# Two causal attentions with experts, then six windowed attention layers

A Trainium2 kernel in raw Bass, and a series of changes to it. Each change is traced through the code, then its result is given.

`pass0` loops over `B` = 8 sequences and stores a token-major sum to `io["sums"]`, while it also fills the feature-major `state` in SBUF. `pass1` runs `DEPTH` = 6 layers over the eight sequences and updates `state` in place, and `pass2` transposes `state` back, adds the stored sums and writes `io["out"]`. Each pass is one block in which the engines run their own loops and meet only through semaphores. `Steps` counts the instructions of one trip under named keys and is primed with one full trip, so that `wait_before` also holds in trip 0; `Ring` hands out the eight PSUM banks in a fixed order, and `full` waits for the tensor engine's fill. `Chain` orders dependent instructions on one engine, and `settle` adds 1 to a semaphore called `passed`.

## The inputs

The reference program's inputs, by name, type and shape:

~~~text
L0_attn_tokens: float32 [8, 512, 128]
L0_attn_wq: float32 [8, 128, 64]
L0_attn_wk: float32 [8, 128, 64]
L0_attn_wv: float32 [8, 128, 64]
L0_attn_wo: float32 [8, 64, 128]
L0_attn_w_lr: float32 [128, 2]
L0_attn_w_target: float32 [128, 128]
L0_attn_w_gates: float32 [128, 8]
L0_attn_rms_w: float32 [128]
L0_ffn_gate_w: float32 [16, 128]
L0_ffn_gate_bias: float32 [16]
L0_ffn_w1: float32 [16, 64, 128]
L0_ffn_w2: float32 [16, 128, 64]
L0_ffn_w3: float32 [16, 64, 128]
L0_ffn_ws1: float32 [64, 128]
L0_ffn_ws2: float32 [128, 64]
L0_ffn_ws3: float32 [64, 128]
L1_attn_Wq: float32 [128, 128]
L1_attn_Wk: float32 [128, 128]
L1_attn_Wv: float32 [128, 128]
L1_attn_Wo: float32 [128, 128]
L1_ffn_Wqkv: float32 [6, 128, 3072]
L1_ffn_q_scale: float32 [6, 64]
L1_ffn_k_scale: float32 [6, 64]
L1_ffn_Wo: float32 [6, 1024, 128]
L1_ffn_ln_g: float32 [6, 128]
L1_ffn_ln_b: float32 [6, 128]
L1_ffn_W1: float32 [6, 128, 682]
L1_ffn_b1: float32 [6, 682]
L1_ffn_W2: float32 [6, 341, 128]
L1_ffn_b2: float32 [6, 128]
~~~

## The kernel

This version passes the check below. Parts that the changes do not touch are left out, as marked.

~~~python
from contextlib import ExitStack
import numpy as np
import concourse.bass as bass
from concourse import mybir
F32 = mybir.dt.float32
BF16 = mybir.dt.bfloat16
ALU = mybir.AluOpType
ACT = mybir.ActivationFunctionType
AX = mybir.AxisListType
P = 128
D = 128
B, N = 8, 512
T = N // P
NEG = -1.0e30
BANKS, BANK = 8, 512
H0, E0 = 8, 64
PAIRS0 = H0 * E0 // P
EXPERTS, INTER, GROUPS, TOPK, TOPG = 16, 64, 4, 4, 2
CH0 = EXPERTS * INTER // P
H1, E1 = 16, 8
HG = 4
DEPTH, HL, EL, WIN = 6, 16, 64, 32
INNER = HL * EL
PAIRSL = INNER // P
DI = int(D * 4 * 2 / 3)
CW = [114, 114, 113]
QK_SCALE = 8.0
TINY = 2.0 ** 24
LN_TINY_HALF = 12.0 * float(np.log(2.0))
class Steps:
    def __init__(self, sem, keys):
        self.sem, self.keys = sem, list(keys)
        self.at = {k: n + 1 for n, k in enumerate(self.keys)}
        self.n = len(self.keys)
        assert len(self.at) == self.n
        self.sent = 0
    def prime(self, eng):
        eng.sem_inc(self.sem, self.n)
    def value(self, it, key):
        return (it + 1) * self.n + self.at[key]
    def before(self, it, key):
        return it * self.n + self.at[key]
    def wait(self, eng, it, key):
        eng.wait_ge(self.sem, self.value(it, key))
    def wait_before(self, eng, it, key):
        eng.wait_ge(self.sem, self.before(it, key))
    def done(self, ins, key):
        assert self.keys[self.sent % self.n] == key, (key, self.keys[self.sent % self.n])
        self.sent += 1
        ins.then_inc(self.sem, 1)
def settle(eng, passed):
    eng.sem_inc(passed, 1)
class Ring:
    def __init__(self, filled, slots, late):
        order = []
        for key, _ in slots:
# ... lines 57 to 62 left out
    def bank(self, key):
        return self.index[key] % BANKS
    def take(self, pe, it, key):
# ... lines 66 to 73 left out
        return self.bank(key)
    def full(self, eng, it, key):
        self.steps.wait(eng, it, key)
        return self.bank(key)
class Chain:
    def __init__(self, eng, sem, n):
        self.eng, self.sem, self.n, self.sent = eng, sem, n, 0
    def link(self, it, ins):
        ins.then_inc(self.sem, 1)
        self.sent += 1
        self.eng.wait_ge(self.sem, it * self.n + self.sent)
    def end(self):
        assert self.sent == self.n, self.sent
        self.sent = 0
def units_of(heads):
    return [(h, i) for h in range(heads) for i in range(T)]
# ... lines 90 to 98 left out
SCORE_HEADS = [(0, 2, 4), (1, 3, 5), (6, 8, 10), (7, 9, 11), (12, 14), (13, 15)]
OUT_HEADS = [(0, 6), (6, 11), (11, 16)]
def order1():
    def project(t):
        return [("qk", t, j) for j in range(4)] + [("v", t, j) for j in range(2)]
    def turn(t):
        return [("t", t, j) for j in range(4)]
    def score(t):
        return [("s", t, g) for g in range(6)]
# ... lines 108 to 110 left out
    def finish(t):
        return [("ot", t, 0), ("ot", t, 1), ("y", t)]
# ... lines 113 to 120 left out
class Shared:
    def __init__(self, nc, ctx):
        def sb(name, shape, dt=F32):
            return ctx.enter_context(nc.sbuf_tensor(name, shape, dt))
# ... lines 125 to 132 left out
        self.psum = [ctx.enter_context(nc.psum_tensor(f"psum{b}", [P, BANK], F32)) for b in range(BANKS)]
def pass0(nc, io, sh, ctx):
    ident, identb, maskc, state, psum = sh.ident, sh.identb, sh.maskc, sh.state, sh.psum
    eps5, epst = sh.eps5, sh.epst
    def sb(name, shape, dt=F32):
        return ctx.enter_context(nc.sbuf_tensor(name, shape, dt))
    def sem(name):
        return ctx.enter_context(nc.semaphore(name))
    def steps(name, keys):
        return Steps(sem(name), keys)
    GR = H0 + EXPERTS
# ... lines 144 to 179 left out
    units = [("a", n) for n in range(len(ua))] + [("b", n) for n in range(len(ub))]
    const_loaded, const_made, x_loaded, stored = sem("const_loaded"), sem("const_made"), sem("x_loaded"), sem("stored")
    measured = steps("measured", ["var", "ms", "var1"])
    normed = steps("normed", ["xn", "tn", "x1n"])
    maxed = steps("maxed", units)
    turned_v = steps("turned_v", [u for u in units if u[1] % 2 == 0])
    o_ready = steps("o_ready", [("a", h) for h in range(H0)] + [("b", h) for h in range(H1)])
    moved = steps("moved", ["tT", "comb", "x1", "sum"])
    gated = steps("gated", range(CH0 + 1))
    rooted = steps("rooted", ["rstd", "rrms", "rstd1"])
    copied = steps("copied", ["xnT", "gr"] + [(a, p) for p in range(PAIRS0) for a in "qk"]
                   + [("v", t) for t in range(T)] + ["ct"] + [("ot", t) for t in range(T)]
                   + ["x1T"] + [(a, g) for g in range(HG) for a in ("q1", "k1")] + ["v1", "ot1"])
    exped = steps("exped", units)
    turned_s = steps("turned_s", [u for u in units if u[1] % 2 == 1])
    silued = steps("silued", range(CH0 + 1))
    link, rlink, passed = sem("link"), sem("rlink"), sem("passed")
    def causal_slots(tag, heads):
        for what, n in causal_order(heads):
            if what == "score":
                yield (tag + "s", n), [(exped, (tag, n))]
            elif what == "turn":
                yield (tag + "pt", n), [(turned_v if n % 2 == 0 else turned_s, (tag, n))]
            elif n % T == 0:
                yield (tag + "o", n // T), [(o_ready, (tag, n // T))]
    slots = [("xt", [(copied, "xnT")]), ("tt", [(moved, "tT")]), ("gr", [(copied, "gr")])]
    slots += [((a, p), [(copied, (a, p))]) for p in range(PAIRS0) for a in "qk"]
    slots += [(("v", t), [(copied, ("v", t))]) for t in range(T)]
    slots += list(causal_slots("a", H0))
    slots += [("ct", [(copied, "ct")])] + [(("ot", t), [(copied, ("ot", t))]) for t in range(T)]
    for c in range(CH0):
        slots += [(("h1", c), [(silued, c)]), (("h3", c), [(gated, c)]), (("cb", c), [(gated, c)])]
    slots += [(("h1", CH0), [(silued, CH0)]), (("h3", CH0), [(gated, CH0)])]
    slots += [("y", [(moved, "x1")]), ("x1t", [(copied, "x1T")])]
    slots += [((a, g), [(copied, (a, g))]) for g in range(HG) for a in ("q1", "k1")]
    slots += [("v1", [(copied, "v1")])]
    slots += list(causal_slots("b", H1))
    slots += [("ot1", [(copied, "ot1")]), ("y1", [(moved, "sum")])]
    late = {(tag + "o", h): (tag + "pt", min(T * h + T, T * heads - 1))
            for tag, heads in (("a", H0), ("b", H1)) for h in range(heads)}
    ring = Ring(sem("filled"), slots, late)
    def chunk(c):
        return P if c < CH0 else INTER
# ... lines 223 to 225 left out
    ALL_LOADED = 16 * (len(loads) + 7)
    ALL_MADE = 9
    with nc.Block() as block:
        @block.sync
        def _(sp):
            for dst, name in loads:
                sp.dma_start(dst[tuple(slice(None) for _ in dst.shape)], io[name]).then_inc(const_loaded, 16)
            sp.dma_start(wgr[:, 0:H0], io["wgates"]).then_inc(const_loaded, 16)
            sp.dma_start(wgr[:, H0:GR], io["wroute"]).then_inc(const_loaded, 16)
            sp.dma_start(gbias[:, :], io["gbias"].partition_broadcast(P)).then_inc(const_loaded, 16)
            sp.dma_start(tie16[:, :, :], io["tie16"].partition_broadcast(P)).then_inc(const_loaded, 16)
            sp.dma_start(tie4[:, :, :], io["tie4"].partition_broadcast(P)).then_inc(const_loaded, 16)
            sp.dma_start(w2[:, 0:CH0, :], io["w2"]).then_inc(const_loaded, 16)
            sp.dma_start(w2[0:INTER, CH0, :], io["ws2"]).then_inc(const_loaded, 16)
            with sp.Fori(0, B) as it:
                moved.wait_before(sp, it, "x1")
                settle(sp, passed)
                sp.dma_start(x[:, :, :], io["x"][bass.ds(it, 1)].rearrange("s (t p) d -> p (s t) d", p=P)
                             ).then_inc(x_loaded, 16)
                moved.wait(sp, it, "sum")
                settle(sp, passed)
                sp.dma_start(io["sums"][bass.ds(it, 1)].rearrange("s (t p) d -> p (s t) d", p=P), sumout[:, :, :]
                             ).then_inc(stored, 16)
            sp.wait_ge(stored, 16 * B)
        @block.gpsimd
        def _(pool):
            for dst, value in ((eps5[:, :], 1e-5), (epst[:, :], float(np.finfo(np.float32).eps)),
                               (sh.lnt[:, :], LN_TINY_HALF), (v[:, :, :, E0:E0 + 1], 1.0),
                               (v1[:, :, :, E1:E1 + 1], 1.0), (state[:, :, :], 0.0)):
                nc.gpsimd.memset(dst, value).then_inc(const_made, 1)
            pool.wait_ge(const_loaded, ALL_LOADED)
            nc.gpsimd.tensor_copy(identb[:, :], ident[:, :]).then_inc(const_made, 1)
            nc.gpsimd.tensor_copy(maskc[:, :], maskc_f[:, :]).then_inc(const_made, 1)
            nc.gpsimd.tensor_copy(sh.maskw[:, :], maskw_f[:, :]).then_inc(const_made, 1)
        @block.tensor
        def _(pe):
# ... lines 262 to 264 left out
            def take(it, key):
                return psum[ring.take(pe, it, key)]
# ... lines 267 to 274 left out
            def causal(it, tag, heads, q_of, k_of, v_of, width):
                for what, n in causal_order(heads):
                    h, i = divmod(n, T)
                    nk = (i + 1) * P
                    if what == "score":
                        ps = take(it, (tag + "s", n))
                        nc.tensor.matmul(ps[:, 0:nk], q_of(h, i), k_of(h, nk), start=True, stop=False)
                        ring.steps.done(nc.tensor.matmul(ps[:, i * P:nk], identb[:, :], maskc[:, :],
                                                         start=False, stop=True), (tag + "s", n))
                    elif what == "turn":
                        exped.wait(pe, it, (tag, n))
                        ps = take(it, (tag + "pt", n))
                        for j in range(i + 1):
                            last = nc.tensor.transpose(ps[:, j * P:(j + 1) * P], prob[:, n % 3, j * P:(j + 1) * P],
                                                       ident[:, :])
                        ring.steps.done(last, (tag + "pt", n))
                    else:
                        if i == 0:
                            take(it, (tag + "o", h))
                        ps = psum[ring.bank((tag + "o", h))]
                        (turned_v if n % 2 == 0 else turned_s).wait(pe, it, (tag, n))
                        for j in range(i + 1):
                            last = nc.tensor.matmul(ps[:, i * width:(i + 1) * width], probT[:, n % 3, j * P:(j + 1) * P],
                                                    v_of(h, j), start=(j == 0), stop=(j == i))
                        if i == T - 1:
                            ring.steps.done(last, (tag + "o", h))
            with pe.Fori(0, B) as it:
# ... lines 302 to 304 left out
                turn4(it, "tt", lambda t: tn[:, t, :])
                copied.wait(pe, it, "xnT")
                moved.wait(pe, it, "tT")
                ps = take(it, "gr")
                for t in range(T):
# ... lines 310 to 317 left out
                for t in range(T):
                    product(it, ("v", t), tT[:, t * P:(t + 1) * P], wv[:, :])
                copied.wait(pe, it, ("v", T - 1))
                causal(it, "a", H0,
                       lambda h, i: qT[64 * (h % 2):64 * (h % 2) + 64, h // 2, i * P:(i + 1) * P],
                       lambda h, nk: kT[64 * (h % 2):64 * (h % 2) + 64, h // 2, 0:nk],
                       lambda h, j: v[:, j, h, :], E0 + 1)
                moved.wait(pe, it, "comb")
                ps = take(it, "ct")
                for t in range(T):
# ... lines 328 to 330 left out
                for t in range(T):
                    turn4(it, ("ot", t), lambda p: o[:, t, p * P:(p + 1) * P])
                copied.wait(pe, it, "ct")
                for c in range(CH0 + 1):
                    m = chunk(c)
# ... lines 336 to 339 left out
                ps = take(it, "y")
                copied.wait(pe, it, ("ot", T - 1))
                gated.wait(pe, it, CH0)
                for t in range(T):
# ... lines 344 to 352 left out
                turn4(it, "x1t", lambda t: x1n[:, t, :])
                copied.wait(pe, it, "x1T")
                for g in range(HG):
                    product(it, ("q1", g), wq1[:, g, :], x1T[:, :])
# ... lines 357 to 361 left out
                ring.steps.done(last, "v1")
                copied.wait(pe, it, "v1")
                causal(it, "b", H1,
                       lambda h, i: qT1[32 * (h % HG):32 * (h % HG) + E1, h // HG, i * P:(i + 1) * P],
# ... lines 366 to 368 left out
                turn4(it, "ot1", lambda t: o1[:, t, :])
                copied.wait(pe, it, "ot1")
                ps = take(it, "y1")
                for t in range(T):
# ... lines 373 to 375 left out
        @block.scalar
        def _(act):
            for s in (rooted, copied, exped, turned_s, silued):
                s.prime(act)
            act.wait_ge(const_loaded, ALL_LOADED)
            act.wait_ge(const_made, ALL_MADE)
            chain = Chain(act, rlink, 3)
            def full(it, key):
                return psum[ring.full(act, it, key)]
            def rsqrt(it, key, out, tmp, src, scale, eps):
                chain.link(it, nc.scalar.activation(tmp, src, ACT.Ln, bias=eps[:, 0:1], scale=scale))
                rooted.done(nc.scalar.activation(out, tmp, ACT.Exp, scale=-0.5), key)
            def copy(it, key, dst, src=None, scale=1.0):
                ps = full(it, key)
                copied.done(nc.scalar.activation(dst, ps[:, :] if src is None else src(ps), ACT.Copy, scale=scale),
                            key if key not in names else names[key])
            names = {"xt": "xnT", "x1t": "x1T"}
            def causal(it, tag, heads):
                us = units_of(heads)
                for n in range(len(us) + 2):
                    if n < len(us):
                        nk = (us[n][1] + 1) * P
                        maxed.wait(act, it, (tag, n))
                        exped.done(nc.scalar.activation(prob[:, n % 3, 0:nk], full(it, (tag + "s", n))[:, 0:nk], ACT.Exp,
                                                        bias=negmax[:, n % 4:n % 4 + 1]), (tag, n))
                    if n >= 2 and n % 2 == 1:
                        nk = (us[n - 2][1] + 1) * P
                        turned_s.done(nc.scalar.copy(probT[:, (n - 2) % 3, 0:nk],
                                                     full(it, (tag + "pt", n - 2))[:, 0:nk]), (tag, n - 2))
            with act.Fori(0, B) as it:
                measured.wait(act, it, "var")
                rsqrt(it, "rstd", rstd[:, :], lnv[:, :], mv[:, :, 1], 1.0, eps5)
                measured.wait(act, it, "ms")
                rsqrt(it, "rrms", rrms[:, :], lnm[:, :], ms[:, :], 1.0 / D, epst)
                copy(it, "xt", xnT[:, :])
# ... lines 411 to 423 left out
                for c in range(CH0 + 1):
                    m = chunk(c)
                    if c >= 2:
                        gated.wait(act, it, c - 2)
                    silued.done(nc.scalar.activation(act1[0:m, c % 2, :], full(it, ("h1", c))[0:m, :], ACT.Silu), c)
                measured.wait(act, it, "var1")
                rsqrt(it, "rstd1", rstd[:, :], lnv[:, :], mv[:, :, 1], 1.0, eps5)
                copy(it, "x1t", x1T[:, :])
# ... lines 432 to 440 left out
        def _(dve):
# ... lines 442 to 446 left out
            V = nc.vector
            def full(it, key):
                return psum[ring.full(dve, it, key)]
            def moments(it, src, key):
                for t in range(T):
                    last = V.bn_stats(stats[:, t, :], src[:, t, :])
                chain.link(it, last)
                settle(dve, passed)
                for t in range(T):
                    last = V.bn_aggr(mv[:, t, :], stats[:, t, :])
                measured.done(last, key)
            def normalize(it, dst, src, key, root, norm):
                measured.wait(dve, it, key)
                rooted.wait(dve, it, root)
                for t in range(T):
                    last = V.tensor_scalar(dst[:, t, :], src[:, t, :], mv[:, t, 0:1], rstd[:, t:t + 1],
                                           ALU.subtract, ALU.mult)
                normed.done(last, norm)
                normed.wait(dve, it, norm)
# ... lines 466 to 474 left out
            def route(it):
                copied.wait(dve, it, "gr")
                chain.link(it, V.tensor_scalar(sig[:, :, :], egr[:, :, :], 1.0, None, ALU.add))
                chain.link(it, V.reciprocal(sig[:, :, :], sig[:, :, :]))
# ... lines 479 to 494 left out
            def causal(it, tag, heads, width, out, gate):
                us = units_of(heads)
                for n in range(len(us) + 4):
                    if n >= 7 and n % T == 3:
                        h = (n - 7) // T
                        e = width - 1
                        ps = full(it, (tag + "o", h))[:, 0:T * width].rearrange("p (t e) -> p t e", t=T)
                        r = rsum[:, h % 2, :]
                        chain.link(it, V.reciprocal(r, ps[:, :, e]))
                        if gate:
                            r = rgate[:, h % 2, :]
                            chain.link(it, V.tensor_tensor(r, rsum[:, h % 2, :], sig[:, :, h], ALU.mult))
                        o_ready.done(V.tensor_tensor(out[:, :, h * e:(h + 1) * e], ps[:, :, 0:e],
                                                     r.unsqueeze(2).to_broadcast([P, T, e]), ALU.mult), (tag, h))
                    if n < len(us):
                        nk = (us[n][1] + 1) * P
                        maxed.done(V.tensor_reduce(negmax[:, n % 4:n % 4 + 1], full(it, (tag + "s", n))[:, 0:nk],
                                                   AX.X, ALU.max, negate=True), (tag, n))
                    if n >= 2 and n % 2 == 0 and n - 2 < len(us):
                        nk = (us[n - 2][1] + 1) * P
                        turned_v.done(V.tensor_copy(probT[:, (n - 2) % 3, 0:nk],
                                                    full(it, (tag + "pt", n - 2))[:, 0:nk]), (tag, n - 2))
                    if gate and n == 4:
                        route(it)
            with dve.Fori(0, B) as it:
# ... lines 520 to 533 left out
                for c in range(CH0 + 1):
                    m = chunk(c)
                    silued.wait(dve, it, c)
                    ps = full(it, ("h3", c))
                    if c < CH0:
                        chain.link(it, V.tensor_tensor(prod[:, c % 2, :], ps[:, :], act1[:, c % 2, :], ALU.mult))
                        gated.done(V.tensor_tensor(hT[:, c, :], full(it, ("cb", c))[:, :], prod[:, c % 2, :], ALU.mult), c)
                    else:
                        gated.done(V.tensor_tensor(hT[0:m, c, :], ps[0:m, :], act1[0:m, c % 2, :], ALU.mult), c)
                moved.done(V.tensor_tensor(x1[:, :, :], full(it, "y")[:, :].rearrange("p (t d) -> p t d", t=T), x[:, :, :],
                                           ALU.add), "x1")
                moved.wait(dve, it, "x1")
                moments(it, x1, "var1")
                normalize(it, x1n, x1, "var1", "rstd1", "x1n")
                copied.wait(dve, it, "x1T")
                V.tensor_copy(state[0:D // 2, bass.ds(it, 1), 0:N].rearrange("p s n -> p (s n)"), x1T[0:D // 2, :])
                V.tensor_copy(state[D // 2:D, bass.ds(it, 1), 1:N + 1].rearrange("p s n -> p (s n)"), x1T[D // 2:D, :])
                causal(it, "b", H1, E1 + 1, o1, False)
                ps = full(it, "y1")
                dve.wait_ge(stored, it * 16)
                moved.done(V.tensor_tensor(sumout[:, :, :], ps[:, :].rearrange("p (t d) -> p t d", t=T), x1[:, :, :],
                                           ALU.add), "sum")
                chain.end()
def pass1(nc, io, sh, ctx):
    ident, identb, maskw, state, psum = sh.ident, sh.identb, sh.maskw, sh.state, sh.psum
    def sb(name, shape, dt=F32):
        return ctx.enter_context(nc.sbuf_tensor(name, shape, dt))
    def sem(name):
        return ctx.enter_context(nc.semaphore(name))
    def steps(name, keys):
        return Steps(sem(name), keys)
    WK = WIN + P
    wqkv, wol = sb("wqkv", [P, 3 * INNER]), sb("wol", [P, PAIRSL, D])
# ... lines 567 to 616 left out
    ocopied = steps("ocopied", [(t, j) for t in range(T) for j in range(2)])
    gelued = steps("gelued", range(3))
    link, rlink, passed = sem("linkl"), sem("rlinkl"), sem("passedl")
    def readers(key):
        kind, at = key[0], key[1:]
        if kind == "qk":
            return [(squared, at)]
        if kind == "v":
            return [(vcopied, at)]
        if kind == "t":
            return [(tcopied, at)]
        if kind == "s":
            return [(exped, at)]
        if kind == "pt":
            return [(turned_s if at[1] % 2 else turned_v, at)]
        if kind == "pp":
            return [(turned_s, (at[0], "pp"))]
        if kind == "o":
            return [(o_ready, at)]
        if kind == "ot":
            return [(ocopied, at)]
        if kind == "y":
            return [(mid, at[0])]
        if kind == "xt":
            return [(ffn, "x2")]
        if kind == "xn":
            return [(ffn, "x2T")]
        if kind == "gate":
            return [(gelued, at[0])]
        if kind == "up":
            return [(hidden, at[0])]
        return [(left, "state")]
    ring = Ring(sem("filledl"), [(key, readers(key)) for key in order], {})
    def keys0(t):
        return (t * P - WIN, 0) if t else (0, WIN)
    with nc.Block() as block:
        @block.sync
        def _(sp):
            sp.dma_start(rot[:, :, :, :], io["rot"]).then_inc(rot_loaded, 16)
            with sp.Fori(0, DEPTH) as l:
                it = l * B
                one = bass.ds(l, 1)
                ring.steps.wait_before(sp, it, ("v", T - 1, 1))
                settle(sp, passed)
                sp.dma_start(wqkv[:, :], io["wqkv"][one].rearrange("l p n -> p (l n)")).then_inc(qkv_loaded, 16)
                parts.wait_before(sp, it, pieces[-1])
                settle(sp, passed)
                sp.wait_ge(scaled, l * 4)
                settle(sp, passed)
                sp.dma_start(qks[:, 0, :], io["qs"][one].to_broadcast([P, EL])).then_inc(qkv_loaded, 16)
                sp.dma_start(qks[:, 1, :], io["ks"][one].to_broadcast([P, EL])).then_inc(qkv_loaded, 16)
                ring.steps.wait_before(sp, it, ("y", T - 1))
                settle(sp, passed)
                sp.dma_start(wol[:, :, :], io["wol"][one].rearrange("l (c p) d -> p (l c) d", p=P)).then_inc(o_loaded, 16)
                left.wait_before(sp, it, "state")
                settle(sp, passed)
                sp.dma_start(w1l[:, :], io["w1l"][one].rearrange("l p n -> p (l n)")).then_inc(ffn_loaded, 16)
                for dst, name in ((lng, "lng"), (lnb, "lnb"), (b2l, "b2l")):
                    sp.dma_start(dst[:, :], io[name][one].rearrange("l p -> p l")).then_inc(ffn_loaded, 16)
                at = 0
                for c, m in enumerate(CW):
                    sp.dma_start(w2l[0:m, c, :], io["w2l"][one][:, at:at + m, :].rearrange("l p d -> p (l d)")
                                 ).then_inc(ffn_loaded, 16)
                    for a in range(2):
                        sp.dma_start(b1l[0:m, a, c:c + 1], io["b1l"][one][:, a * DI + at:a * DI + at + m]
                                     .rearrange("l p -> p l")).then_inc(ffn_loaded, 16)
                    at += m
        FFN_LOADS = 4 + 3 * 3
        @block.gpsimd
        def _(pool):
            for s in (fetched, summed_rot, rotated):
                s.prime(pool)
            nc.gpsimd.memset(vl[:, :, :, EL:EL + 1], 1.0).then_inc(made, 1)
            nc.gpsimd.memset(xm[:, :], 0.0).then_inc(made, 1)
            pool.wait_ge(rot_loaded, 16)
            with pool.Fori(0, DEPTH) as l:
                pool.wait_ge(qkv_loaded, l * 48 + 48)
                parts.wait_before(pool, l * B, pieces[-1])
                for a in range(2):
                    scale = qks[:, a, :].rearrange("p (two c) -> p two c", two=2)
                    for b, own in ((2 * a, scale), (2 * a + 1, scale[:, ::-1, :])):
                        nc.gpsimd.tensor_tensor(
                            rots[:, b, :, :].rearrange("p t (two c) -> p t two c", two=2),
                            rot[:, b, :, :].rearrange("p t (two c) -> p t two c", two=2),
                            own.unsqueeze(1).to_broadcast([P, T, 2, EL // 2]), ALU.mult).then_inc(scaled, 1)
                with pool.Fori(0, B) as s:
                    it = l * B + s
                    mid.wait_before(pool, it, T - 1)
                    fetched.done(nc.gpsimd.tensor_copy(xw[:, :], state[:, bass.ds(s, 1), :].rearrange("p s n -> p (s n)")), "xw")
                    for t in range(T):
                        for j in range(4):
                            parts.wait(pool, it, (t, j))
                            summed_rot.done(nc.gpsimd.tensor_tensor(cosd[:, t % 2, j, :], cosd[:, t % 2, j, :],
                                                                    sind[:, t % 2, j, :], ALU.add), (t, j))
                        rooted.wait(pool, it, t)
                        for j in range(4):
                            if t:
                                ring.steps.wait(pool, it, ("t", t - 1, j))
                            else:
                                ring.steps.wait_before(pool, it, ("t", T - 1, j))
                            summed_rot.wait(pool, it, (t, j))
                            rotated.done(nc.gpsimd.tensor_tensor(
                                qk[:, j, :].rearrange("p (h c) -> p h c", c=EL),
                                cosd[:, t % 2, j, :].rearrange("p (h c) -> p h c", c=EL),
                                rn[:, t % 2, 8 * j:8 * j + 8].unsqueeze(2).to_broadcast([P, 8, EL]), ALU.mult), (t, j))
# ... lines 722 to 816 left out
        def _(act):
            for s in (squared, vcopied, rooted, tcopied, exped, turned_s, ocopied, gelued):
                s.prime(act)
            act.wait_ge(made, 2)
            chain = Chain(act, rlink, T + 1)
            def read(it, key):
                kind, at = key[0], key[1:]
                t = at[0] if at else 0
                if kind in ("up", "y2", "y", "o", "xn") or (kind == "pt" and at[1] % 2 == 0):
                    return
                ps = psum[ring.full(act, it, key)]
                if kind == "qk":
                    parts.wait(act, it, at)
                    n = 4 * t + at[1]
                    if n >= 2:
                        summed.wait(act, it, pieces[n - 2])
                    else:
                        summed.wait_before(act, it, pieces[n - 2])
                    squared.done(nc.scalar.activation(sq[:, n % 2, :], ps[:, :], ACT.Square), at)
                elif kind == "v":
                    vcopied.done(nc.scalar.copy(vl[:, t, 8 * at[1]:8 * at[1] + 8, 0:EL],
                                                ps[:, :].rearrange("p (h c) -> p h c", c=EL)), at)
                    if at[1] == 1:
                        clamped.wait(act, it, t)
                        chain.link(it, nc.scalar.activation(lns[:, :], ssc[:, t % 2, :], ACT.Ln))
                        rooted.done(nc.scalar.activation(rn[:, t % 2, :], lns[:, :], ACT.Exp, scale=-0.5,
                                                         bias=sh.lnt[:, 0:1]), t)
                elif kind == "t":
                    src = ps[:, :].rearrange("p (c n) -> p c n", n=P)
                    dst = qTl[:, t % 2, 4 * at[1]:4 * at[1] + 4, :] if at[1] < 2 else \
                        kTl[:, 4 * at[1] - 8:4 * at[1] - 4, t * P:(t + 1) * P]
                    tcopied.done(nc.scalar.copy(dst, src), at)
                elif kind == "s":
                    maxed.wait(act, it, at)
                    _, c0 = keys0(t)
                    for n, h in enumerate(SCORE_HEADS[at[1]]):
                        col = 3 * at[1] + n - (at[1] == 5)
                        last = nc.scalar.activation(probl[:, t % 2, h, c0:WK], ps[:, n * WK + c0:(n + 1) * WK], ACT.Exp,
                                                    bias=negmaxl[:, t % 2, col:col + 1])
                    exped.done(last, at)
                elif kind == "pt":
                    turned_s.done(nc.scalar.copy(pT[:, 4 * at[1]:4 * at[1] + 4, :], ps[:, :].rearrange("p (h n) -> p h n", n=P)), at)
                elif kind == "pp":
                    turned_s.done(nc.scalar.copy(pP[P - WIN:P, :, :], ps[0:WIN, :].rearrange("p (h n) -> p h n", n=WIN)), (t, "pp"))
                elif kind == "ot":
                    ocopied.done(nc.scalar.copy(oTl[:, t % 2, 4 * at[1]:4 * at[1] + 4, :],
                                                ps[:, :].rearrange("p (c n) -> p c n", n=P)), at)
                elif kind == "xt":
                    ffn.wait(act, it, "var")
                    chain.link(it, nc.scalar.activation(lnv[:, :], mv[:, :, 1], ACT.Ln, bias=sh.eps5[:, 0:1]))
                    rooted.done(nc.scalar.activation(rstd[:, :], lnv[:, :], ACT.Exp, scale=-0.5), "ffn")
                elif kind == "gate":
                    if t == 2:
                        hidden.wait(act, it, 0)
                    m = CW[t]
                    gelued.done(nc.scalar.activation(gel[0:m, t % 2, :], ps[0:m, :], ACT.Gelu, bias=b1l[0:m, 1, t:t + 1]), t)
            with act.Fori(0, DEPTH) as l:
                with act.Fori(0, B) as s:
                    it = l * B + s
                    for key in order:
                        if key == ("gate", 0):
                            act.wait_ge(ffn_loaded, (l + 1) * (16 * FFN_LOADS))
                        read(it, key)
                    chain.end()
        @block.vector
        def _(dve):
            for s in (parts, summed, clamped, maxed, turned_v, o_ready, mid, ffn, hidden, left):
                s.prime(dve)
            dve.wait_ge(made, 2)
            V = nc.vector
            chain = Chain(dve, link, LINKS1)
            HALF = D // 2
            def unshift(ins_of, it_rows=((0, HALF, 0), (HALF, D, 1))):
                for a, b, d in it_rows:
                    last = ins_of(a, b, d)
                return last
            def sum_squares(it, piece):
                squared.wait(dve, it, piece)
                j = piece[1]
                summed.done(V.tensor_reduce(ss[:, 8 * j:8 * j + 8], sq[:, j % 2, :].rearrange("p (h c) -> p h c", c=EL),
                                            AX.X, ALU.add), piece)
            def read(it, s, key):
                kind, at = key[0], key[1:]
                t = at[0] if at else 0
                if kind == "v" and at[1] == 0:
                    sum_squares(it, (t, 3))
                    summed.wait(dve, it, (t, 3))
                    clamped.done(V.tensor_scalar(ssc[:, t % 2, :], ss[:, :], 1e-24, TINY, ALU.max, ALU.mult), t)
                if kind in ("v", "t", "pp", "ot", "gate") or (kind == "pt" and at[1] % 2):
                    return
                ps = psum[ring.full(dve, it, key)]
                if kind == "qk":
                    j = at[1]
                    if t >= 2:
# ... lines 911 to 913 left out
                    table = 2 * (j // 2)
                    heads = ps[:, :].rearrange("p (h two c) -> p h two c", two=2, c=EL // 2)
                    by_head = lambda a: a.rearrange("p (h c) -> p h c", c=EL)
                    wide = lambda a: a.unsqueeze(1).to_broadcast([P, 8, EL])
                    V.tensor_tensor(by_head(cosd[:, t % 2, j, :]), by_head(ps[:, :]), wide(rots[:, table, t, :]), ALU.mult)
                    halves = lambda a: a.rearrange("p h (two c) -> p h two c", two=2)
                    parts.done(V.tensor_tensor(halves(by_head(sind[:, t % 2, j, :])), heads[:, :, ::-1, :],
                                               halves(wide(rots[:, table + 1, t, :])), ALU.mult), at)
                    if j:
                        sum_squares(it, (t, j - 1))
                elif kind == "s":
                    _, c0 = keys0(t)
                    nh = len(SCORE_HEADS[at[1]])
                    col = 3 * at[1] - (at[1] == 5)
                    blocks = ps[:, 0:nh * WK].rearrange("p (h k) -> p h k", k=WK)
                    maxed.done(V.tensor_reduce(negmaxl[:, t % 2, col:col + nh], blocks[:, :, c0:WK], AX.X, ALU.max, negate=True), at)
                elif kind == "pt":
                    turned_v.done(V.tensor_copy(pT[:, 4 * at[1]:4 * at[1] + 4, :], ps[:, :].rearrange("p (h n) -> p h n", n=P)), at)
                elif kind == "o":
# ... lines 933 to 936 left out
                    o_ready.done(V.tensor_tensor(on[:, t % 2, a * EL:b * EL].rearrange("p (h c) -> p h c", c=EL),
                                                 blocks[:, :, 0:EL],
                                                 rs[:, t % 2, a:b].unsqueeze(2).to_broadcast([P, b - a, EL]), ALU.mult), at)
                elif kind == "y":
                    last = unshift(lambda a, b, d: V.tensor_tensor(xm[a:b, t * P + d:(t + 1) * P + d], ps[a:b, 0:P],
                                                                   xw[a:b, t * P + d:(t + 1) * P + d], ALU.add))
                    mid.done(last, t)
                elif kind == "xt":
                    for c in range(T):
                        last = V.bn_stats(stats[:, c, :], ps[:, c * P:(c + 1) * P])
                    chain.link(it, last)
                    settle(dve, passed)
                    for c in range(T):
                        last = V.bn_aggr(mv[:, c, :], stats[:, c, :])
                    ffn.done(last, "var")
                    ffn.wait(dve, it, "var")
                    rooted.wait(dve, it, "ffn")
                    for c in range(T):
                        last = V.tensor_scalar(x2[:, c, :], ps[:, c * P:(c + 1) * P], mv[:, c, 0:1], rstd[:, c:c + 1],
                                               ALU.subtract, ALU.mult)
                    ffn.done(last, "x2")
                elif kind == "xn":
                    ffn.done(V.tensor_scalar(x2T[:, :], ps[:, :], lng[:, 0:1], lnb[:, 0:1], ALU.mult, ALU.add), "x2T")
                elif kind == "up":
                    m = CW[t]
                    gelued.wait(dve, it, t)
                    hidden.done(V.scalar_tensor_tensor(out=hf[0:m, t, :], in0=ps[0:m, :], scalar=b1l[0:m, 0, t:t + 1],
                                                       in1=gel[0:m, t % 2, :], op0=ALU.add, op1=ALU.mult), t)
                else:
                    last = unshift(lambda a, b, d: V.scalar_tensor_tensor(
                        out=state[a:b, bass.ds(s, 1), d:N + d].rearrange("p s n -> p (s n)"), in0=ps[a:b, :],
                        scalar=b2l[a:b, 0:1], in1=xm[a:b, d:N + d], op0=ALU.add, op1=ALU.add))
                    left.done(last, "state")
            with dve.Fori(0, DEPTH) as l:
                with dve.Fori(0, B) as s:
                    it = l * B + s
                    dve.wait_ge(scaled, l * 4 + 4)
                    for key in order:
                        if key == ("xn",):
                            dve.wait_ge(ffn_loaded, (l + 1) * (16 * FFN_LOADS))
                        read(it, s, key)
                    chain.end()
def pass2(nc, io, sh, ctx):
    ident, state, psum = sh.ident, sh.state, sh.psum
    def sb(name, shape, dt=F32):
        return ctx.enter_context(nc.sbuf_tensor(name, shape, dt))
    def sem(name):
        return ctx.enter_context(nc.semaphore(name))
    xf, sums, out = sb("xf", [P, N]), sb("sums_in", [P, T, D]), sb("outs", [P, T, D])
    straight, turned, added, loaded, stored, passed = (sem(n) for n in ("straight", "turned", "added", "loaded",
                                                                         "stored2", "passed2"))
    tokens = "s (t p) d -> p (s t) d"
    with nc.Block() as block:
        @block.sync
        def _(sp):
            with sp.Fori(0, B) as s:
                sp.wait_ge(added, s)
                settle(sp, passed)
                sp.dma_start(sums[:, :, :], io["sums"][bass.ds(s, 1)].rearrange(tokens, p=P)).then_inc(loaded, 16)
                sp.wait_ge(added, s + 1)
                settle(sp, passed)
                sp.dma_start(io["out"][bass.ds(s, 1)].rearrange(tokens, p=P), out[:, :, :]).then_inc(stored, 16)
            sp.wait_ge(stored, 16 * B)
        @block.scalar
        def _(act):
            with act.Fori(0, B) as s:
                act.wait_ge(turned, s)
                one = bass.ds(s, 1)
                nc.scalar.copy(xf[0:D // 2, :], state[0:D // 2, one, 0:N].rearrange("p s n -> p (s n)"))
                nc.scalar.copy(xf[D // 2:D, :], state[D // 2:D, one, 1:N + 1].rearrange("p s n -> p (s n)")
                               ).then_inc(straight, 1)
        @block.tensor
        def _(pe):
            with pe.Fori(0, B) as s:
                pe.wait_ge(straight, s + 1)
                pe.wait_ge(added, s)
                for t in range(T):
                    last = nc.tensor.transpose(psum[0][:, t * P:(t + 1) * P], xf[:, t * P:(t + 1) * P], ident[:, :])
                last.then_inc(turned, 1)
        @block.vector
        def _(dve):
            with dve.Fori(0, B) as s:
                dve.wait_ge(turned, s + 1)
                dve.wait_ge(loaded, s * 16 + 16)
                dve.wait_ge(stored, s * 16)
                nc.vector.tensor_tensor(out[:, :, :], psum[0][:, :].rearrange("p (t d) -> p t d", t=T), sums[:, :, :],
                                        ALU.add).then_inc(added, 1)
LINKS0 = 59
LINKS1 = 13
def build(nc, io):
    with ExitStack() as ctx:
# ... lines 1028 to 1055 left out
def kernel(**inputs):
# ... lines 1057 to 1089 left out
    io = {k[3:]: nc.dram_tensor(k, v.shape, mybir.dt.from_np(v.dtype), kind="ExternalInput").ap()
          for k, v in arrays.items()}
    io["out"] = nc.dram_tensor("out", (B, N, D), F32, kind="ExternalOutput").ap()
    io["sums"] = nc.dram_tensor("sums", (B, N, D), F32, kind="Internal").ap()
# ... lines 1094 to 1097 left out
~~~

## The check

Each version is built for the chip and then run in the instruction-level simulator with its race detector on. The run must end, and the outputs must be finite and agree with the reference within bounds. A version can fail by a data race (a PSUM bank conflict among them), a semaphore race, a deadlock, NaN or inf, wrong values, a read of memory that it has not written, or a refusal by the build. The simulator fills memory that was never written with NaN and refuses most reads of bytes that still belong to an earlier tile.

## Change 1, to the kernel above

~~~diff
--- before.py
+++ after.py
@@ -237,6 +237,7 @@
             sp.dma_start(tie4[:, :, :], io["tie4"].partition_broadcast(P)).then_inc(const_loaded, 16)
             sp.dma_start(w2[:, 0:CH0, :], io["w2"]).then_inc(const_loaded, 16)
             sp.dma_start(w2[0:INTER, CH0, :], io["ws2"]).then_inc(const_loaded, 16)
+            sp.sem_inc(stored, 16)
             with sp.Fori(0, B) as it:
                 moved.wait_before(sp, it, "x1")
                 settle(sp, passed)
@@ -246,7 +247,7 @@
                 settle(sp, passed)
                 sp.dma_start(io["sums"][bass.ds(it, 1)].rearrange("s (t p) d -> p (s t) d", p=P), sumout[:, :, :]
                              ).then_inc(stored, 16)
-            sp.wait_ge(stored, 16 * B)
+            sp.wait_ge(stored, 16 * B + 16)
         @block.gpsimd
         def _(pool):
             for dst, value in ((eps5[:, :], 1e-5), (epst[:, :], float(np.finfo(np.float32).eps)),
@@ -550,7 +551,7 @@
                 V.tensor_copy(state[D // 2:D, bass.ds(it, 1), 1:N + 1].rearrange("p s n -> p (s n)"), x1T[D // 2:D, :])
                 causal(it, "b", H1, E1 + 1, o1, False)
                 ps = full(it, "y1")
-                dve.wait_ge(stored, it * 16)
+                dve.wait_ge(stored, it * 16 + 16)
                 moved.done(V.tensor_tensor(sumout[:, :, :], ps[:, :].rearrange("p (t d) -> p t d", t=T), x1[:, :, :],
                                            ALU.add), "sum")
                 chain.end()
@@ -661,7 +662,7 @@
                 sp.dma_start(wqkv[:, :], io["wqkv"][one].rearrange("l p n -> p (l n)")).then_inc(qkv_loaded, 16)
                 parts.wait_before(sp, it, pieces[-1])
                 settle(sp, passed)
-                sp.wait_ge(scaled, l * 4)
+                sp.wait_ge(scaled, l * 4 + 4)
                 settle(sp, passed)
                 sp.dma_start(qks[:, 0, :], io["qs"][one].to_broadcast([P, EL])).then_inc(qkv_loaded, 16)
                 sp.dma_start(qks[:, 1, :], io["ks"][one].to_broadcast([P, EL])).then_inc(qkv_loaded, 16)
@@ -686,6 +687,7 @@
         def _(pool):
             for s in (fetched, summed_rot, rotated):
                 s.prime(pool)
+            pool.sem_inc(scaled, 4)
             nc.gpsimd.memset(vl[:, :, :, EL:EL + 1], 1.0).then_inc(made, 1)
             nc.gpsimd.memset(xm[:, :], 0.0).then_inc(made, 1)
             pool.wait_ge(rot_loaded, 16)
@@ -970,7 +972,7 @@
             with dve.Fori(0, DEPTH) as l:
                 with dve.Fori(0, B) as s:
                     it = l * B + s
-                    dve.wait_ge(scaled, l * 4 + 4)
+                    dve.wait_ge(scaled, l * 4 + 8)
                     for key in order:
                         if key == ("xn",):
                             dve.wait_ge(ffn_loaded, (l + 1) * (16 * FFN_LOADS))
@@ -1007,18 +1009,20 @@
                                ).then_inc(straight, 1)
         @block.tensor
         def _(pe):
+            pe.sem_inc(turned, 1)
             with pe.Fori(0, B) as s:
                 pe.wait_ge(straight, s + 1)
-                pe.wait_ge(added, s)
+                pe.wait_ge(added, s + 1)
                 for t in range(T):
                     last = nc.tensor.transpose(psum[0][:, t * P:(t + 1) * P], xf[:, t * P:(t + 1) * P], ident[:, :])
                 last.then_inc(turned, 1)
         @block.vector
         def _(dve):
+            dve.sem_inc(added, 1)
             with dve.Fori(0, B) as s:
-                dve.wait_ge(turned, s + 1)
+                dve.wait_ge(turned, s + 2)
                 dve.wait_ge(loaded, s * 16 + 16)
-                dve.wait_ge(stored, s * 16)
+                dve.wait_ge(stored, s * 16 + 16)
                 nc.vector.tensor_tensor(out[:, :, :], psum[0][:, :].rearrange("p (t d) -> p t d", t=T), sums[:, :, :],
                                         ALU.add).then_inc(added, 1)
 LINKS0 = 59
~~~

The change adds initial increments to `stored` in `pass0`, `scaled` in `pass1` and `turned` and `added` in `pass2`, and raises a number of the waits on these and on `pass2`'s `stored`. Two things are to be checked: whether `pass2`'s scalar wait on `turned` keeps `xf` unwritten until the previous transposes have read it, and whether `pass2`'s sync waits on `added` keep each store behind its add into `out`.

`pe.sem_inc(turned, 1)` puts `turned` at 1 and each trip's last transpose adds 1, so it stands at s + 1 once trips 0 to s - 1 have been transposed. Scalar still runs `act.wait_ge(turned, s)`. In trip 1 that asks for 1, which the initial increment alone supplies. Without that increment the value could come only from trip 0's transposes, which wait on `straight` from trip 0's copies. Now trip 1's copy into `xf[0:D // 2, :]` is ordered neither behind trip 0's write of the same rows nor behind the transposes that read them: a data race on `xf`.

`dve.sem_inc(added, 1)` likewise opens `sp.wait_ge(added, s + 1)` in trip 0, so the store can read `out` before any add. This second fault is met later. Scalar's engine queue takes eight instructions, so trip 1's copy enters right behind trip 0's two. The store follows a load of `sums` on sync.

Verdict: it fails with a data race.

Result: the version failed with a data race.

~~~text
RaceCondition: Single-core race (core 0)
WRITE(xf) without proper synchronization with prior op WRITE(xf) which is Activation instruction #8041, but this WRITE is only synchronized with Activation instructions through #8040.
Prior Instruction I-6542 : ACT TensorCopy out=[dt.float32@xf_set:[[512, 64], [1, 512]]] in=[dt.float32@state_set:R[Activation_tmp_6547][[4104, 64], [1, 512]]] 
Current Instruction I-6542 : ACT TensorCopy out=[dt.float32@xf_set:[[512, 64], [1, 512]]] in=[dt.float32@state_set:R[Activation_tmp_6547][[4104, 64], [1, 512]]] 
~~~

## Change 2, to the kernel above

~~~diff
--- before.py
+++ after.py
@@ -237,6 +237,7 @@
             sp.dma_start(tie4[:, :, :], io["tie4"].partition_broadcast(P)).then_inc(const_loaded, 16)
             sp.dma_start(w2[:, 0:CH0, :], io["w2"]).then_inc(const_loaded, 16)
             sp.dma_start(w2[0:INTER, CH0, :], io["ws2"]).then_inc(const_loaded, 16)
+            sp.sem_inc(stored, 16)
             with sp.Fori(0, B) as it:
                 moved.wait_before(sp, it, "x1")
                 settle(sp, passed)
@@ -246,7 +247,7 @@
                 settle(sp, passed)
                 sp.dma_start(io["sums"][bass.ds(it, 1)].rearrange("s (t p) d -> p (s t) d", p=P), sumout[:, :, :]
                              ).then_inc(stored, 16)
-            sp.wait_ge(stored, 16 * B)
+            sp.wait_ge(stored, 16 * B + 16)
         @block.gpsimd
         def _(pool):
             for dst, value in ((eps5[:, :], 1e-5), (epst[:, :], float(np.finfo(np.float32).eps)),
@@ -550,7 +551,7 @@
                 V.tensor_copy(state[D // 2:D, bass.ds(it, 1), 1:N + 1].rearrange("p s n -> p (s n)"), x1T[D // 2:D, :])
                 causal(it, "b", H1, E1 + 1, o1, False)
                 ps = full(it, "y1")
-                dve.wait_ge(stored, it * 16)
+                dve.wait_ge(stored, it * 16 + 16)
                 moved.done(V.tensor_tensor(sumout[:, :, :], ps[:, :].rearrange("p (t d) -> p t d", t=T), x1[:, :, :],
                                            ALU.add), "sum")
                 chain.end()
@@ -661,7 +662,7 @@
                 sp.dma_start(wqkv[:, :], io["wqkv"][one].rearrange("l p n -> p (l n)")).then_inc(qkv_loaded, 16)
                 parts.wait_before(sp, it, pieces[-1])
                 settle(sp, passed)
-                sp.wait_ge(scaled, l * 4)
+                sp.wait_ge(scaled, l * 4 + 4)
                 settle(sp, passed)
                 sp.dma_start(qks[:, 0, :], io["qs"][one].to_broadcast([P, EL])).then_inc(qkv_loaded, 16)
                 sp.dma_start(qks[:, 1, :], io["ks"][one].to_broadcast([P, EL])).then_inc(qkv_loaded, 16)
@@ -686,6 +687,7 @@
         def _(pool):
             for s in (fetched, summed_rot, rotated):
                 s.prime(pool)
+            pool.sem_inc(scaled, 4)
             nc.gpsimd.memset(vl[:, :, :, EL:EL + 1], 1.0).then_inc(made, 1)
             nc.gpsimd.memset(xm[:, :], 0.0).then_inc(made, 1)
             pool.wait_ge(rot_loaded, 16)
@@ -970,7 +972,7 @@
             with dve.Fori(0, DEPTH) as l:
                 with dve.Fori(0, B) as s:
                     it = l * B + s
-                    dve.wait_ge(scaled, l * 4 + 4)
+                    dve.wait_ge(scaled, l * 4 + 8)
                     for key in order:
                         if key == ("xn",):
                             dve.wait_ge(ffn_loaded, (l + 1) * (16 * FFN_LOADS))
@@ -1000,25 +1002,27 @@
         @block.scalar
         def _(act):
             with act.Fori(0, B) as s:
-                act.wait_ge(turned, s)
+                act.wait_ge(turned, s + 1)
                 one = bass.ds(s, 1)
                 nc.scalar.copy(xf[0:D // 2, :], state[0:D // 2, one, 0:N].rearrange("p s n -> p (s n)"))
                 nc.scalar.copy(xf[D // 2:D, :], state[D // 2:D, one, 1:N + 1].rearrange("p s n -> p (s n)")
                                ).then_inc(straight, 1)
         @block.tensor
         def _(pe):
+            pe.sem_inc(turned, 1)
             with pe.Fori(0, B) as s:
                 pe.wait_ge(straight, s + 1)
-                pe.wait_ge(added, s)
+                pe.wait_ge(added, s + 1)
                 for t in range(T):
                     last = nc.tensor.transpose(psum[0][:, t * P:(t + 1) * P], xf[:, t * P:(t + 1) * P], ident[:, :])
                 last.then_inc(turned, 1)
         @block.vector
         def _(dve):
+            dve.sem_inc(added, 1)
             with dve.Fori(0, B) as s:
-                dve.wait_ge(turned, s + 1)
+                dve.wait_ge(turned, s + 2)
                 dve.wait_ge(loaded, s * 16 + 16)
-                dve.wait_ge(stored, s * 16)
+                dve.wait_ge(stored, s * 16 + 16)
                 nc.vector.tensor_tensor(out[:, :, :], psum[0][:, :].rearrange("p (t d) -> p t d", t=T), sums[:, :, :],
                                         ALU.add).then_inc(added, 1)
 LINKS0 = 59
~~~

The change starts `pass0`'s `stored`, `pass1`'s `scaled` and `pass2`'s `turned` and `added` one step higher and raises waits on them, `pass2`'s scalar wait on `turned` and vector wait on `stored` included. Two things are to be checked: whether `pass2`'s sync block stores `out` only after the same iteration's add has written it, and whether the scalar copies overwrite `xf` only after the previous transposes have finished.

`dve.sem_inc(added, 1)` puts `added` at 1 before the loop, and add s leaves it at s + 2. Sync's waits still ask for s before the load and `sp.wait_ge(added, s + 1)` before the store. In trip 0 the store asks for 1, which is there already. The vector add of trip 0 waits on `dve.wait_ge(stored, s * 16 + 16)`, which is 16. `pass2`'s `stored` starts at 0 and only the stores raise it, so the add needs trip 0's store to have completed. The order is store 0, then add 0. That add is the first writer of `out`, so the store reads bytes that `pass2` has never written.

The scalar side holds. `turned` starts at 1, trip s's transposes leave it at s + 2, and `act.wait_ge(turned, s + 1)` therefore waits for trip s - 1's transposes before `xf` is overwritten.

The check refuses the first store's read of `out`. On the chip each later store would carry the previous trip's add.

Verdict: it reads memory that it has not written, or goes out of bounds.

Result: the version read memory that it had not written, or went out of bounds.

~~~text
RuntimeError: Attempt to read data for sbuf tensor outs (id: 124) accessed memory that's potentially conflicting with
  - wqkv (line 561, 
~~~

## Change 3, to the kernel above

~~~diff
--- before.py
+++ after.py
@@ -237,6 +237,7 @@
             sp.dma_start(tie4[:, :, :], io["tie4"].partition_broadcast(P)).then_inc(const_loaded, 16)
             sp.dma_start(w2[:, 0:CH0, :], io["w2"]).then_inc(const_loaded, 16)
             sp.dma_start(w2[0:INTER, CH0, :], io["ws2"]).then_inc(const_loaded, 16)
+            sp.sem_inc(stored, 16)
             with sp.Fori(0, B) as it:
                 moved.wait_before(sp, it, "x1")
                 settle(sp, passed)
@@ -246,7 +247,7 @@
                 settle(sp, passed)
                 sp.dma_start(io["sums"][bass.ds(it, 1)].rearrange("s (t p) d -> p (s t) d", p=P), sumout[:, :, :]
                              ).then_inc(stored, 16)
-            sp.wait_ge(stored, 16 * B)
+            sp.wait_ge(stored, 16 * B + 16)
         @block.gpsimd
         def _(pool):
             for dst, value in ((eps5[:, :], 1e-5), (epst[:, :], float(np.finfo(np.float32).eps)),
@@ -550,7 +551,7 @@
                 V.tensor_copy(state[D // 2:D, bass.ds(it, 1), 1:N + 1].rearrange("p s n -> p (s n)"), x1T[D // 2:D, :])
                 causal(it, "b", H1, E1 + 1, o1, False)
                 ps = full(it, "y1")
-                dve.wait_ge(stored, it * 16)
+                dve.wait_ge(stored, it * 16 + 16)
                 moved.done(V.tensor_tensor(sumout[:, :, :], ps[:, :].rearrange("p (t d) -> p t d", t=T), x1[:, :, :],
                                            ALU.add), "sum")
                 chain.end()
@@ -661,7 +662,7 @@
                 sp.dma_start(wqkv[:, :], io["wqkv"][one].rearrange("l p n -> p (l n)")).then_inc(qkv_loaded, 16)
                 parts.wait_before(sp, it, pieces[-1])
                 settle(sp, passed)
-                sp.wait_ge(scaled, l * 4)
+                sp.wait_ge(scaled, l * 4 + 4)
                 settle(sp, passed)
                 sp.dma_start(qks[:, 0, :], io["qs"][one].to_broadcast([P, EL])).then_inc(qkv_loaded, 16)
                 sp.dma_start(qks[:, 1, :], io["ks"][one].to_broadcast([P, EL])).then_inc(qkv_loaded, 16)
@@ -686,6 +687,7 @@
         def _(pool):
             for s in (fetched, summed_rot, rotated):
                 s.prime(pool)
+            pool.sem_inc(scaled, 4)
             nc.gpsimd.memset(vl[:, :, :, EL:EL + 1], 1.0).then_inc(made, 1)
             nc.gpsimd.memset(xm[:, :], 0.0).then_inc(made, 1)
             pool.wait_ge(rot_loaded, 16)
@@ -970,7 +972,7 @@
             with dve.Fori(0, DEPTH) as l:
                 with dve.Fori(0, B) as s:
                     it = l * B + s
-                    dve.wait_ge(scaled, l * 4 + 4)
+                    dve.wait_ge(scaled, l * 4 + 8)
                     for key in order:
                         if key == ("xn",):
                             dve.wait_ge(ffn_loaded, (l + 1) * (16 * FFN_LOADS))
@@ -989,14 +991,15 @@
     with nc.Block() as block:
         @block.sync
         def _(sp):
+            sp.sem_inc(stored, 16)
             with sp.Fori(0, B) as s:
-                sp.wait_ge(added, s)
+                sp.wait_ge(added, s + 1)
                 settle(sp, passed)
                 sp.dma_start(sums[:, :, :], io["sums"][bass.ds(s, 1)].rearrange(tokens, p=P)).then_inc(loaded, 16)
-                sp.wait_ge(added, s + 1)
+                sp.wait_ge(added, s + 2)
                 settle(sp, passed)
                 sp.dma_start(io["out"][bass.ds(s, 1)].rearrange(tokens, p=P), out[:, :, :]).then_inc(stored, 16)
-            sp.wait_ge(stored, 16 * B)
+            sp.wait_ge(stored, 16 * B + 16)
         @block.scalar
         def _(act):
             with act.Fori(0, B) as s:
@@ -1007,18 +1010,20 @@
                                ).then_inc(straight, 1)
         @block.tensor
         def _(pe):
+            pe.sem_inc(turned, 1)
             with pe.Fori(0, B) as s:
                 pe.wait_ge(straight, s + 1)
-                pe.wait_ge(added, s)
+                pe.wait_ge(added, s + 1)
                 for t in range(T):
                     last = nc.tensor.transpose(psum[0][:, t * P:(t + 1) * P], xf[:, t * P:(t + 1) * P], ident[:, :])
                 last.then_inc(turned, 1)
         @block.vector
         def _(dve):
+            dve.sem_inc(added, 1)
             with dve.Fori(0, B) as s:
-                dve.wait_ge(turned, s + 1)
+                dve.wait_ge(turned, s + 2)
                 dve.wait_ge(loaded, s * 16 + 16)
-                dve.wait_ge(stored, s * 16)
+                dve.wait_ge(stored, s * 16 + 16)
                 nc.vector.tensor_tensor(out[:, :, :], psum[0][:, :].rearrange("p (t d) -> p t d", t=T), sums[:, :, :],
                                         ALU.add).then_inc(added, 1)
 LINKS0 = 59
~~~

The change gives `stored` in `pass0` and `pass2`, `scaled`, `turned` and `added` an initial increment and raises waits on them, those of `pass2`'s sync block included. Two things are to be checked: whether `pass2`'s sync waits on `added` order the load of `sums` and the store of `out` around each add, and whether `pass2`'s scalar wait on `turned` orders the copies into `xf` after the previous transposes.

In `pass2`, `added` starts at 1 and add s leaves it at s + 2. `sp.wait_ge(added, s + 1)` holds the load until add s - 1 has read `sums`, and `sp.wait_ge(added, s + 2)` holds the store until add s has written `out`. `sp.sem_inc(stored, 16)` matches `dve.wait_ge(stored, s * 16 + 16)`, so add s follows store s - 1. The sync waits order both transfers.

`turned` also starts at 1, from `pe.sem_inc(turned, 1)`, and trip s's last transpose leaves it at s + 2. Vector was raised to `s + 2`, but scalar keeps `act.wait_ge(turned, s)`. Trip s then needs only the transposes up to trip s - 2. In trip 1 it asks for 1, which no transpose has to supply.

Scalar therefore goes from trip 0's two copies straight to `nc.scalar.copy(xf[0:D // 2, :], ...)` of trip 1. No semaphore places this write behind trip 0's write of the same half of `xf`, or behind the transposes that read it. That is a data race on `xf`.

Verdict: it fails with a data race.

Result: the version failed with a data race.

~~~text
RaceCondition: Single-core race (core 0)
WRITE(xf) without proper synchronization with prior op WRITE(xf) which is Activation instruction #8041, but this WRITE is only synchronized with Activation instructions through #8040.
Prior Instruction I-6545 : ACT TensorCopy out=[dt.float32@xf_set:[[512, 64], [1, 512]]] in=[dt.float32@state_set:R[Activation_tmp_6550][[4104, 64], [1, 512]]] 
Current Instruction I-6545 : ACT TensorCopy out=[dt.float32@xf_set:[[512, 64], [1, 512]]] in=[dt.float32@state_set:R[Activation_tmp_6550][[4104, 64], [1, 512]]] 
~~~

## Change 4, to the kernel above

~~~diff
--- before.py
+++ after.py
@@ -945,7 +945,6 @@
                     for c in range(T):
                         last = V.bn_stats(stats[:, c, :], ps[:, c * P:(c + 1) * P])
                     chain.link(it, last)
-                    settle(dve, passed)
                     for c in range(T):
                         last = V.bn_aggr(mv[:, c, :], stats[:, c, :])
                     ffn.done(last, "var")
@@ -983,18 +982,15 @@
     def sem(name):
         return ctx.enter_context(nc.semaphore(name))
     xf, sums, out = sb("xf", [P, N]), sb("sums_in", [P, T, D]), sb("outs", [P, T, D])
-    straight, turned, added, loaded, stored, passed = (sem(n) for n in ("straight", "turned", "added", "loaded",
-                                                                         "stored2", "passed2"))
+    straight, turned, added, loaded, stored = (sem(n) for n in ("straight", "turned", "added", "loaded", "stored2"))
     tokens = "s (t p) d -> p (s t) d"
     with nc.Block() as block:
         @block.sync
         def _(sp):
             with sp.Fori(0, B) as s:
                 sp.wait_ge(added, s)
-                settle(sp, passed)
                 sp.dma_start(sums[:, :, :], io["sums"][bass.ds(s, 1)].rearrange(tokens, p=P)).then_inc(loaded, 16)
                 sp.wait_ge(added, s + 1)
-                settle(sp, passed)
                 sp.dma_start(io["out"][bass.ds(s, 1)].rearrange(tokens, p=P), out[:, :, :]).then_inc(stored, 16)
             sp.wait_ge(stored, 16 * B)
         @block.scalar
~~~

The change removes the `settle` call between `bn_stats` and `bn_aggr` in `pass1`, both `settle` calls in `pass2`'s sync loop, and `pass2`'s `passed` semaphore. Two things are to be checked: whether `bn_aggr` reads `stats` only after every `bn_stats` has finished, and whether each `dma_start` in `pass2` is ordered behind the vector add that its wait on `added` names.

`chain.link(it, last)` hangs an increment on the fourth `bn_stats` and then runs `self.eng.wait_ge(self.sem, it * self.n + self.sent)` on vector itself. The increment fires when that instruction completes, and vector's queue is strict FIFO, so the three earlier `bn_stats` are ahead of it and the four `bn_aggr` stand behind the wait. `settle` only does `eng.sem_inc(passed, 1)`; it contains no wait. The order on `stats` lies in the link, and the link count per trip stays at 13.

In `pass2`, add s takes `added` to s + 1. The load waits for s, so add s - 1 has finished with `sums`; the store waits for s + 1, so add s has written `out`. The Trainium skill, "DMA: Bandwidth & Descriptors", says that a semaphore wait happens on the issuing sequencer before dispatch, so each `dma_start` is held by the wait in front of it. Vector closes the other direction with `loaded` at `s * 16 + 16` and `stored` at `s * 16`. No wait in `pass2`, and none in the printed lines of `pass1`, names `passed`, so dropping its increments removes no edge.

Verdict: it passes the check.

Result: the version passed the check.

## Change 5, to the kernel above

~~~diff
--- before.py
+++ after.py
@@ -184,7 +184,7 @@
     maxed = steps("maxed", units)
     turned_v = steps("turned_v", [u for u in units if u[1] % 2 == 0])
     o_ready = steps("o_ready", [("a", h) for h in range(H0)] + [("b", h) for h in range(H1)])
-    moved = steps("moved", ["tT", "comb", "x1", "sum"])
+    moved = steps("moved", ["tT", "comb", "x1", "state", "sum"])
     gated = steps("gated", range(CH0 + 1))
     rooted = steps("rooted", ["rstd", "rrms", "rstd1"])
     copied = steps("copied", ["xnT", "gr"] + [(a, p) for p in range(PAIRS0) for a in "qk"]
@@ -210,7 +210,7 @@
     for c in range(CH0):
         slots += [(("h1", c), [(silued, c)]), (("h3", c), [(gated, c)]), (("cb", c), [(gated, c)])]
     slots += [(("h1", CH0), [(silued, CH0)]), (("h3", CH0), [(gated, CH0)])]
-    slots += [("y", [(moved, "x1")]), ("x1t", [(copied, "x1T")])]
+    slots += [("y", [(moved, "x1")]), ("x1t", [(copied, "x1T"), (moved, "state")])]
     slots += [((a, g), [(copied, (a, g))]) for g in range(HG) for a in ("q1", "k1")]
     slots += [("v1", [(copied, "v1")])]
     slots += list(causal_slots("b", H1))
@@ -545,9 +545,10 @@
                 moved.wait(dve, it, "x1")
                 moments(it, x1, "var1")
                 normalize(it, x1n, x1, "var1", "rstd1", "x1n")
-                copied.wait(dve, it, "x1T")
-                V.tensor_copy(state[0:D // 2, bass.ds(it, 1), 0:N].rearrange("p s n -> p (s n)"), x1T[0:D // 2, :])
-                V.tensor_copy(state[D // 2:D, bass.ds(it, 1), 1:N + 1].rearrange("p s n -> p (s n)"), x1T[D // 2:D, :])
+                ps = full(it, "x1t")
+                V.tensor_copy(state[0:D // 2, bass.ds(it, 1), 0:N].rearrange("p s n -> p (s n)"), ps[0:D // 2, :])
+                moved.done(V.tensor_copy(state[D // 2:D, bass.ds(it, 1), 1:N + 1].rearrange("p s n -> p (s n)"),
+                                         ps[D // 2:D, :]), "state")
                 causal(it, "b", H1, E1 + 1, o1, False)
                 ps = full(it, "y1")
                 dve.wait_ge(stored, it * 16)
@@ -620,7 +621,7 @@
     def readers(key):
         kind, at = key[0], key[1:]
         if kind == "qk":
-            return [(squared, at)]
+            return [(parts, at), (squared, at)]
         if kind == "v":
             return [(vcopied, at)]
         if kind == "t":
@@ -826,7 +827,6 @@
                     return
                 ps = psum[ring.full(act, it, key)]
                 if kind == "qk":
-                    parts.wait(act, it, at)
                     n = 4 * t + at[1]
                     if n >= 2:
                         summed.wait(act, it, pieces[n - 2])
@@ -890,18 +890,9 @@
                 for a, b, d in it_rows:
                     last = ins_of(a, b, d)
                 return last
-            def sum_squares(it, piece):
-                squared.wait(dve, it, piece)
-                j = piece[1]
-                summed.done(V.tensor_reduce(ss[:, 8 * j:8 * j + 8], sq[:, j % 2, :].rearrange("p (h c) -> p h c", c=EL),
-                                            AX.X, ALU.add), piece)
             def read(it, s, key):
                 kind, at = key[0], key[1:]
                 t = at[0] if at else 0
-                if kind == "v" and at[1] == 0:
-                    sum_squares(it, (t, 3))
-                    summed.wait(dve, it, (t, 3))
-                    clamped.done(V.tensor_scalar(ssc[:, t % 2, :], ss[:, :], 1e-24, TINY, ALU.max, ALU.mult), t)
                 if kind in ("v", "t", "pp", "ot", "gate") or (kind == "pt" and at[1] % 2):
                     return
                 ps = psum[ring.full(dve, it, key)]
@@ -919,8 +910,11 @@
                     halves = lambda a: a.rearrange("p h (two c) -> p h two c", two=2)
                     parts.done(V.tensor_tensor(halves(by_head(sind[:, t % 2, j, :])), heads[:, :, ::-1, :],
                                                halves(wide(rots[:, table + 1, t, :])), ALU.mult), at)
-                    if j:
-                        sum_squares(it, (t, j - 1))
+                    squared.wait(dve, it, at)
+                    summed.done(V.tensor_reduce(ss[:, 8 * j:8 * j + 8], by_head(sq[:, j % 2, :]), AX.X, ALU.add), at)
+                    if j == 3:
+                        summed.wait(dve, it, at)
+                        clamped.done(V.tensor_scalar(ssc[:, t % 2, :], ss[:, :], 1e-24, TINY, ALU.max, ALU.mult), t)
                 elif kind == "s":
                     _, c0 = keys0(t)
                     nh = len(SCORE_HEADS[at[1]])
~~~

The change makes vector fill `state` from the `x1t` bank, drops scalar's wait on `parts`, sums each `sq` piece in its own `qk` step, and adds `state` and `parts` as ring readers. Two things are to be checked: whether the ring refills `x1t` and `qk` banks only after both engines have read them, and whether scalar and vector never access one such bank at the same time.

`readers` now gives `[(parts, at), (squared, at)]` for a `qk` bank, and the `x1t` slot lists `(copied, "x1T"), (moved, "state")`. `parts` rides on the second of vector's two reads and `"state"` on the second of its two copies, behind the first in vector's FIFO queue. Both engines are therefore named as readers for a refill.

`full` waits only for the tensor engine's fill. Scalar sends `"rstd1"` and next runs `copy(it, "x1t", x1T[:, :])`, reading all 128 partitions. Vector uses that `rstd` in `normalize`, then runs `ps = full(it, "x1t")` and copies `ps[0:D // 2, :]`. The old `copied.wait(dve, it, "x1T")` is gone, so one fill releases both engines into the same bank and quadrants. The Trainium skill, "PSUM — Partial Sum Buffer", counts two reads as a collision too.

In `pass1`, scalar's Square and vector's `cosd` and `sind` reads lose their order in the same way. `pass1` works on the `state` that `pass0` fills, so the conflict on `x1t` is met first.

Verdict: it fails with a data race.

Result: the version failed with a data race.

~~~text
PsumBankConflict: PSUM bank conflict (core 0): DVE READ(psum7) and the earlier Activation READ(psum7) both use PSUM bank 7, partitions 0-31, and nothing orders them: the earlier instruction is Activation instruction #83 and engine DVE is only synchronized with Activation instructions through #82. Two engines may not access one 2048-byte PSUM bank within the same 32-partition quadrant at the same time, reads included and whether or not their bytes overlap (here partitions 0-127 on Activation and 0-63 on DVE): the bank is one single-ported RAM per partition and the hardware does not arbitrate. On trn2 the NEFF runs to completion and NRT reports TRAINIUM_NC_ERROR_TYPE_PSUM_COLLISION (NRT_EXEC_COMPLETED_WITH_ERR, code 1004), a colliding read can return corrupted data and a colliding Activation or DVE write is mostly dropped; measured for every pairing of a PE write, an Activation read or write and a DVE read or write in one block, clean across quadrants and across banks. Order the two with a semaphore wait, or put them on different banks. (neuron-cc's scheduler fences such pairs, in a pass concourse does not run; Tile serializes the accesses to each PSUM bank.)
[cut]
~~~

## Change 6, to the kernel above

~~~diff
--- before.py
+++ after.py
@@ -826,7 +826,6 @@
                     return
                 ps = psum[ring.full(act, it, key)]
                 if kind == "qk":
-                    parts.wait(act, it, at)
                     n = 4 * t + at[1]
                     if n >= 2:
                         summed.wait(act, it, pieces[n - 2])
~~~

The change removes the scalar engine's wait on `parts` before it squares a `qk` bank into `sq`. Two things are to be checked: whether the tensor engine refills a `qk` bank only after vector's reads for `cosd` and `sind` have finished, given that `readers` lists `squared` for it, and whether the scalar and vector reads of one `qk` bank are kept apart in time.

`readers` returns `[(squared, at)]` for a `qk` bank, while vector reads it twice, for `cosd` and for `sind`, and signals `parts` on the second. With `parts.wait(act, it, at)` in place, `squared` came after `parts` and so stood for vector's reads as well. Now `squared` says only that scalar has finished, and the ring's entry no longer covers vector.

A refill comes only when the ring reaches that bank again, eight slots on; the two reads of one fill meet sooner. Both engines pass `ring.full` on the same step. Scalar's other wait names `summed` of `pieces[n - 2]`. For (t, 2) that is the sum of (t, 0), which vector sends in its (t, 1) step, before it reads (t, 2). For the first piece of trip 0, `wait_before` is met by `prime` alone.

Nothing thus separates scalar's Square from vector's `cosd` read of that bank. Both cover 128 partitions, and under the Trainium skill, "PSUM — Partial Sum Buffer", two engines reading one bank and quadrant together collide.

Verdict: it fails with a data race.

Result: the version failed with a data race.

~~~text
PsumBankConflict: PSUM bank conflict (core 0): Activation READ(psum0) and the earlier DVE READ(psum0) both use PSUM bank 0, partitions 0-31, and nothing orders them: the earlier instruction is DVE instruction #2225 and engine Activation is only synchronized with DVE instructions through #2224. Two engines may not access one 2048-byte PSUM bank within the same 32-partition quadrant at the same time, reads included and whether or not their bytes overlap (here partitions 0-127 on DVE and 0-127 on Activation): the bank is one single-ported RAM per partition and the hardware does not arbitrate. On trn2 the NEFF runs to completion and NRT reports TRAINIUM_NC_ERROR_TYPE_PSUM_COLLISION (NRT_EXEC_COMPLETED_WITH_ERR, code 1004), a colliding read can return corrupted data and a colliding Activation or DVE write is mostly dropped; measured for every pairing of a PE write, an Activation read or write and a DVE read or write in one block, clean across quadrants and across banks. Order the two with a semaphore wait, or put them on different banks. (neuron-cc's scheduler fences such pairs, in a pass concourse does not run; Tile serializes the accesses to each PSUM bank.)
[cut]
~~~
